# A change to a kernel

A Trainium2 kernel in raw Bass. Each change is traced through the code before it is run; then its result is given, and at the end why.

## The inputs

From the reference program:

~~~python
kernel_name = 'mk_hybrid_d1_jaxref_r4_1c4de5'
~~~

The reference program's inputs, by name, type and shape:

~~~text
L0_attn_a_x: float32 [1, 2048, 512]
L0_attn_a_w_project: float32 [1536, 512]
L0_attn_a_w_out: float32 [512, 512]
L0_attn_b_time_decay: float32 [512]
L0_attn_b_time_first: float32 [512]
L0_attn_b_time_mix_k: float32 [1, 1, 512]
L0_attn_b_time_mix_v: float32 [1, 1, 512]
L0_attn_b_time_mix_r: float32 [1, 1, 512]
L0_attn_b_key_w: float32 [512, 512]
L0_attn_b_value_w: float32 [512, 512]
L0_attn_b_receptance_w: float32 [512, 512]
L0_attn_b_output_w: float32 [512, 512]
L0_ffn_gate_w: float32 [512, 32]
L0_ffn_w_gate: float32 [32, 512, 352]
L0_ffn_w_up: float32 [32, 512, 352]
L0_ffn_w_down: float32 [32, 352, 512]
L0_ffn_sw_gate: float32 [512, 704]
L0_ffn_sw_up: float32 [512, 704]
L0_ffn_sw_down: float32 [704, 512]
~~~

## The kernel

This version passes the check below. Parts that the changes do not touch are left out, as marked.

~~~python
from contextlib import ExitStack
import numpy as np
import concourse.bass as bass
from concourse import mybir
F32 = mybir.dt.float32
F32R = mybir.dt.float32r
BF16 = mybir.dt.bfloat16
I32 = mybir.dt.int32
U32 = mybir.dt.uint32
ALU = mybir.AluOpType
ACT = mybir.ActivationFunctionType
AX = mybir.AxisListType
P = 128
T = 2048
D = 512
KD = D // P
NT = T // P
BT = 4
NB = NT // BT
BW = BT * P
NH = 16
HD = D // NH
# ... lines 23 to 25 left out
class Chain:
    def __init__(self, eng, sem):
        self.eng, self.sem, self.n = eng, sem, 0
    def step(self, instruction):
        instruction.then_inc(self.sem, 1)
        self.n += 1
    def wait(self):
        self.eng.wait_ge(self.sem, self.n)
    def link(self, instruction):
        self.step(instruction)
        self.wait()
# ... lines 37 to 39 left out
    def sem(self, name):
        self.sems.append(self.nc.alloc_semaphore(name=name))
        return self.sems[-1]
# ... lines 43 to 50 left out
class Norm:
# ... lines 52 to 62 left out
    def vector_stats(self, chain, b, x):
        v = chain.eng
        for t in range(BT):
            chain.step(v.bn_stats(self.stats[:, b, t, :], x[:, t, :]))
        chain.wait()
        for t in range(BT):
            chain.step(v.bn_aggr(self.mean_var[:, b, t, :], self.stats[:, b, t, :]))
        chain.wait()
        v.tensor_scalar(self.var[:, b, :], self.mean_var[:, b, :, 1], EPS, None, ALU.add).then_inc(self.var_ready, 1)
# ... lines 72 to 74 left out
    def vector_rstd(self, chain, b):
        v = chain.eng
        v.wait_ge(self.std_ready, b + 1)
        chain.link(v.reciprocal(self.r0[:, b, :], self.std[:, b, :]))
        chain.link(v.tensor_tensor(self.half[:, b, :], self.r0[:, b, :], self.r0[:, b, :], ALU.mult))
        chain.link(v.tensor_tensor(self.half[:, b, :], self.half[:, b, :], self.var[:, b, :], ALU.mult))
        chain.link(v.tensor_scalar(self.half[:, b, :], self.half[:, b, :], -0.5, 1.5, ALU.mult, ALU.add))
        chain.link(v.tensor_tensor(self.rstd[:, b, :], self.r0[:, b, :], self.half[:, b, :], ALU.mult))
    def vector_normalize(self, v, b, t, out, x):
        return v.tensor_scalar(out, x, self.mean_var[:, b, t, 0:1], self.rstd[:, b, t:t + 1],
                               ALU.subtract, ALU.mult)
# ... lines 86 to 90 left out
def stage_qkv(k, x, wqkv, ident, values, qk_hi, qk_lo):
    nc = k.nc
    with ExitStack() as s:
        def sb(name, shape, dt=F32):
            return s.enter_context(nc.sbuf_tensor(name, shape, dt))
# ... lines 96 to 103 left out
        p_turn = s.enter_context(nc.psum_tensor("a_p_turn", [P, 2, BW], F32))
# ... lines 105 to 109 left out
        steps = k.sem("a_vector_steps")
# ... lines 111 to 115 left out
        lo_ready = k.sem("a_lo_ready")
# ... lines 117 to 121 left out
        with nc.Block() as block:
            @block.sync
            def _(sp):
# ... lines 125 to 128 left out
                for b in range(NB):
                    for c in range(NQK):
# ... lines 131 to 133 left out
                        sp.wait_ge(lo_ready, n + 1)
# ... lines 135 to 141 left out
            def _(act):
                for b in range(NB):
                    norm.scalar_root(act, b)
                for b in range(NB):
                    for i in range(PER):
                        n = b * PER + i
                        act.wait_ge(product, n + 1)
                        if i < NQK:
# ... lines 150 to 152 left out
                            act.activation(hi[:, q % NS, :], p_mm[:, n % 4, :], ACT.Copy).then_inc(hi_ready, 1)
                        else:
                            t = b * BT + i - NQK
                            act.activation(values[:, t, :], p_mm[:, n % 4, :], ACT.Copy).then_inc(v_ready, 1)
            @block.vector
            def _(v):
                chain = Chain(v, steps)
# ... lines 160 to 169 left out
                for b in range(NB):
                    for c in range(NQK):
# ... lines 172 to 175 left out
                        v.tensor_tensor(lo[:, q % NS, :], p_mm[:, (b * PER + c) % 4, :], hi[:, q % NS, :].bitcast(F32), ALU.subtract).then_inc(lo_ready, 1)
            @block.tensor
            def _(pe):
# ... lines 179 to 189 left out
                for b in range(NB):
                    pe.wait_ge(xT_ready, (b + 1) * KD)
                    for i in range(PER):
                        n = b * PER + i
                        if n >= 4:
                            f = n - 4
                            fb, fi = f // PER, f % PER
                            if fi < NQK:
                                pe.wait_ge(lo_ready, fb * NQK + fi + 1)
# ... lines 199 to 208 left out
                        m.then_inc(product, 1)
def stage_attention(k, ident, values, qk_hi, qk_lo, shift_rows, heads_out):
    nc = k.nc
# ... lines 212 to 237 stand in the diff
        zeros_b = sb("b_zeros", [P, P], BF16)
        part_max = sb("b_part_max", [P, NT, 2])
        neg_max = sb("b_neg_max", [P, NT])
        shift = sb("b_shift", [P, 2, NT])
        shift_t = sb("b_shift_t", [2 * NT, P])
        out_t = sb("b_out_t", [KV, 2, BW])
        recip = sb("b_recip", [P, BT, 1])
        p_rows = s.enter_context(nc.psum_tensor("b_p_rows", [P, NROWB, UW], F32))
        p_cols = s.enter_context(nc.psum_tensor("b_p_cols", [P, NCOL, BW], F32))
        p_out = s.enter_context(nc.psum_tensor("b_p_out", [P, BW], F32))
        p_turn = s.enter_context(nc.psum_tensor("b_p_turn", [P, BW], F32))
        turned_out = p_turn[:, 0:BT * KV].rearrange("p (t c) -> p t c", t=BT)
        turned_shift = p_turn[0:2 * NT, BT * KV:BT * KV + P]
# ... lines 251 to 257 stand in the diff
        shift_ready = k.sem("b_shift_ready")
        shift_turned = k.sem("b_shift_turned")
        shift_copied = k.sem("b_shift_copied")
        shift_stored = k.sem("b_shift_stored")
        shift_loaded = k.sem("b_shift_loaded")
        cols_ready = k.sem("b_cols_ready")
        probs_ready = k.sem("b_probs_ready")
        probs_free = k.sem("b_probs_free")
        out_free = k.sem("b_out_free")
        out_turned = k.sem("b_out_turned")
# ... lines 268 to 273 stand in the diff
                chain = Chain(pool, blank)
                for i in range(2):
                    chain.link(pool.memset(k_stack[i][NPART:P, :].bitcast(F32), 1.0))
# ... lines 277 to 283 stand in the diff
                pool.affine_select(out=mask[:], in_=zeros_b[:], compare_op=ALU.is_ge, fill=MASKED,
# ... lines 285 to 290 stand in the diff
                def load_stacks(head, i):
                    for part, (q, kk) in enumerate(((qk_hi, qk_hi), (qk_hi, qk_lo), (qk_lo, qk_hi))):
                        dst = slice(part * HD, (part + 1) * HD)
                        sp.dma_start(q_stack[i][dst, :].bitcast(F32), q[bass.ds(head * HD, HD), :]).then_inc(loaded[i], 16)
                        sp.dma_start(k_stack[i][dst, :].bitcast(F32), kk[bass.ds(head * HD + D, HD), :]).then_inc(loaded[i], 16)
# ... lines 296 to 304 left out
                with sp.Fori(0, NH // 2) as r:
                    for i in range(2):
                        n = r * 2 + i
                        move_shift(n + 1, 1 - i)
                        sp.wait_ge(probs_free, (n + 1) * NSTEP + NPROB)
                        load_stacks((n + 2) % NH, i)
                for i in range(2):
                    sp.wait_ge(loaded[i], (NH // 2 + 1) * LOADED)
            @block.scalar
# ... lines 314 to 344 stand in the diff
                def reduce_unit(n, u):
                    t, half = units[u]
                    w = min((t + 1) * P - half * UW, UW)
                    v.wait_ge(rows_ready, n * NU + u + 1)
                    v.tensor_reduce(part_max[:, t, half:half + 1], p_rows[:, u % NROWB, 0:w], AX.X, ALU.max).then_inc(rows_free, 1)
                def head_shift(n):
                    v.wait_ge(rows_free, (n + 1) * NU + NROWB)
                    v.tensor_reduce(neg_max[:], part_max[:], AX.X, ALU.max, negate=True).then_inc(chain_max, 1)
                    v.wait_ge(chain_max, n * 2 + 1)
                    v.tensor_copy(shift[:, 0, :].bitcast(F32R), neg_max[:]).then_inc(chain_max, 1)
                    v.wait_ge(chain_max, n * 2 + 2)
# ... lines 356 to 364 stand in the diff
                for u in range(NU):
                    reduce_unit(0, u)
                head_shift(0)
                with v.Fori(0, NH // 2) as r:
                    for i in range(2):
                        n = r * 2 + i
# ... lines 371 to 379 stand in the diff
                pe.wait_ge(const, N_CONST)
                pe.sem_inc(probs_free, NPROB)
                def rows_unit(n, i, u):
                    t, half = units[u]
                    w = min((t + 1) * P - half * UW, UW)
                    pe.wait_ge(rows_free, n * NU + u + 1)
                    for c in range(0, w, BW):
                        cw = min(BW, w - c)
                        diagonal = half * UW + c + cw == (t + 1) * P
                        mm = pe.matmul(p_rows[:, u % NROWB, c:c + cw], q_stack[i][0:NPART, t * P:(t + 1) * P],
                                       k_stack[i][0:NPART, half * UW + c:half * UW + c + cw], start=True, stop=not diagonal)
                        if diagonal:
                            mm = pe.matmul(p_rows[:, u % NROWB, c + cw - P:c + cw], ident_b[:], mask[:], start=False, stop=True)
# ... lines 393 to 399 stand in the diff
                    d = max(kt - j * BT, 0) * P
                    mm = pe.matmul(p_cols[:, m % NCOL, 0:BW - d], k_stack[i][0:NROW, kt * P:(kt + 1) * P],
                                   q_stack[i][0:NROW, j * BW + d:(j + 1) * BW], start=True, stop=kt < j * BT)
                    if kt >= j * BT:
                        mm = pe.matmul(p_cols[:, m % NCOL, 0:P], ident_b[:], mask_t[:], start=False, stop=True)
                    mm.then_inc(cols_ready, 1)
                def products(n, i, m):
                    j, kt = steps[m]
# ... lines 408 to 416 stand in the diff
                    for t in range(BT):
                        mm = pe.transpose(turned_out[:, t, :], out_t[:, j % 2, t * P:(t + 1) * P], ident[0:KV, 0:KV])
                    mm.then_inc(out_turned, 1)
                pe.wait_ge(loaded[0], LOADED)
                for u in range(NU):
                    rows_unit(0, 0, u)
                turn_shift(0)
                with pe.Fori(0, NH // 2) as r:
                    for i in range(2):
                        n = r * 2 + i
                        pe.wait_ge(shift_loaded, (n + 1) * 16)
                        pe.wait_ge(v_head_ready, n + 1)
                        for m in range(NSTEP):
                            scores(n, i, m)
                            if m == FIRST:
# ... lines 432 to 443 stand in the diff
    nc = k.nc
    with ExitStack() as s:
        def sb(name, shape, dt=F32):
            return s.enter_context(nc.sbuf_tensor(name, shape, dt))
        w = sb("c_w", [P, KD, D])
        heads_t = sb("c_heads_t", [P, 2, KD, P])
        p_turn = s.enter_context(nc.psum_tensor("c_p_turn", [P, 2, KD, P], F32))
# ... lines 451 to 454 left out
        with nc.Block() as block:
# ... lines 456 to 460 left out
            def _(act):
                for t in range(NT):
# ... lines 463 to 465 left out
                    act.activation(heads_t[:, t % 2, :, :], p_turn[:, t % 2, :, :], ACT.Copy).then_inc(turned_copied, 1)
            @block.vector
            def _(v):
                v.wait_ge(x_loaded, 16)
                for t in range(NT):
                    v.wait_ge(product, t + 1)
                    v.tensor_tensor(resid[:, t, :], p_mm[:, t % 2, :], resid[:, t, :], ALU.add).then_inc(added, 1)
# ... lines 473 to 512 left out
class Dispatch:
    def __init__(self, k, scope, name):
        def sb(what, shape, dt):
            return scope.enter_context(k.nc.sbuf_tensor(f"{name}_{what}", shape, dt))
# ... lines 517 to 522 left out
def stage_router(k, name, ident, resid, gate_w, shared_up, shared_down, xn_rows, acc_rows, disp):
    nc = k.nc
    with ExitStack() as s:
        def sb(what, shape, dt=F32):
            return s.enter_context(nc.sbuf_tensor(f"{name}_{what}", shape, dt))
# ... lines 528 to 590 left out
        def sem(what):
            return k.sem(f"{name}_{what}")
        w_loaded, gate_loaded = sem("w_loaded"), sem("gate_loaded")
        consts, pool_steps, steps = sem("consts"), sem("pool_steps"), sem("vector_steps")
# ... lines 595 to 607 left out
        with nc.Block() as block:
# ... lines 609 to 629 left out
            def _(pool):
# ... lines 631 to 645 left out
                for b in range(NB):
                    for f in range(NF):
# ... lines 648 to 653 left out
                        pool.tensor_tensor(hidden[0:z, b % 2, f, :], act_gate[0:z, n % NG, :], up[0:z, n % NG, :], ALU.mult).then_inc(hidden_ready, 1)
                    for i in range(BT):
# ... lines 656 to 659 left out
                        pool.tensor_tensor(acc[:, t % 2, :], down[:, t % 2, :], resid[:, t, :], ALU.add).then_inc(acc_ready, 1)
            @block.scalar
            def _(act):
# ... lines 663 to 665 left out
                act.activation(score[:], top[:, :, 0:TOPK], ACT.Exp, scale=-1.0).then_inc(exp_ready, 1)
                for b in range(NB):
                    for f in range(NF):
# ... lines 669 to 675 left out
                        act.activation(up[0:z, n % NG, :], p_mm[0:z, 2 * (n % 2) + 1, :], ACT.Copy).then_inc(up_copied, 1)
                    for i in range(BT):
# ... lines 678 to 681 left out
                        act.activation(down[:, t % 2, :], p_down[:], ACT.Copy).then_inc(down_copied, 1)
            @block.vector
            def _(v):
                chain = Chain(v, steps)
# ... lines 686 to 701 left out
                for g in range(GROUPS):
                    rival = group_max[:, :, g:g + 1]
                    if g > 0:
                        chain.step(v.tensor_tensor(beaten[:, :, 0:g], rival.to_broadcast([P, NT, g]), group_max[:, :, 0:g], ALU.is_gt))
                    if g < GROUPS - 1:
                        chain.step(v.tensor_tensor(beaten[:, :, g + 1:GROUPS], rival.to_broadcast([P, NT, GROUPS - 1 - g]),
                                                   group_max[:, :, g + 1:GROUPS], ALU.is_ge))
                    chain.link(v.memset(beaten[:, :, g:g + 1], 0.0))
                    chain.link(v.tensor_tensor(rank[:], rank[:], beaten[:], ALU.add))
                chain.link(v.tensor_scalar(penalty[:], rank[:], GROUPS_KEPT - 0.5, LOWEST, ALU.is_gt, ALU.mult))
                chain.link(v.tensor_tensor(masked[:].rearrange("p t (g e) -> p t g e", g=GROUPS),
                                           logits[:].rearrange("p t (g e) -> p t g e", g=GROUPS),
                                           penalty[:].unsqueeze(3).to_broadcast([P, NT, GROUPS, EPG]), ALU.add))
# ... lines 715 to 717 left out
                for t in range(NT):
                    chain.step(v.max_index(top_id[:, t, :], top[:, t, :], masked[:, t, :]))
                chain.wait()
                chain.link(v.tensor_copy(top_idf[:], top_id[:]))
                for kk in range(TOPK):
                    chain.step(v.tensor_tensor(chosen[:, kk, :, :], iota_e[:].unsqueeze(1).to_broadcast([P, NT, E]),
                                               top_idf[:, :, kk:kk + 1].to_broadcast([P, NT, E]), ALU.is_equal))
                chain.wait()
                chain.link(v.tensor_tensor(taken[:], chosen[:, 0], chosen[:, 1], ALU.add))
                for kk in range(2, TOPK):
                    chain.link(v.tensor_tensor(taken[:], taken[:], chosen[:, kk], ALU.add))
                v.tensor_copy(taken_b[:], taken[:].rearrange("p t e -> p (t e)")).then_inc(taken_ready, 1)
                v.wait_ge(exp_ready, 1)
                chain.link(v.tensor_scalar(score[:], score[:], 1.0, None, ALU.add))
                chain.link(v.reciprocal(score[:], score[:]))
                chain.link(v.tensor_reduce(score_sum[:], score[:], AX.X, ALU.add))
                chain.link(v.reciprocal(score_sum[:], score_sum[:]))
                chain.link(v.tensor_tensor(weight[:], score[:], score_sum[:].unsqueeze(2).to_broadcast([P, NT, TOPK]), ALU.mult))
# ... lines 736 to 756 left out
                for n, (kk, t) in enumerate(hots):
# ... lines 758 to 761 left out
                    v.tensor_scalar(tile_hot[:, r, 0, :], iota_p[:], tile_of[:, kk, t:t + 1], token1[:, t:t + 1], ALU.is_equal, ALU.mult).then_inc(hot_ready, 1)
                    v.tensor_scalar(tile_hot[:, r, 1, :], iota_p[:], tile_of[:, kk, t:t + 1], weight[:, t, kk:kk + 1], ALU.is_equal, ALU.mult).then_inc(hot_ready, 1)
# ... lines 764 to 770 left out
                chain.step(v.tensor_scalar(disp.row_ids[:, 0:TILES], unfilled[:], -1.0, None, ALU.add))
                chain.link(v.tensor_scalar(ended[:], end[:], own_p[:], None, ALU.is_le))
                chain.link(v.tensor_reduce(of_tile[:, 0:1], ended[:], AX.X, ALU.add))
                chain.link(v.tensor_scalar(of_tile[:, 0:1], of_tile[:, 0:1], float(E - 1), None, ALU.min))
                chain.link(v.tensor_scalar(third_i[:], of_tile[:, 0:1], 171.0, None, ALU.mult))
                chain.link(v.tensor_scalar(third_i[:], third_i[:], 9, None, ALU.arith_shift_right))
                chain.link(v.tensor_copy(third_f[:], third_i[:]))
                chain.link(v.scalar_tensor_tensor(of_tile[:, 1:2], third_f[:], -float(SLOTS), of_tile[:, 0:1], ALU.mult, ALU.add))
                v.tensor_scalar(of_tile[:, 1:2], of_tile[:, 1:2], float(WORDS), None, ALU.mult).then_inc(column_ready, 1)
                v.wait_ge(row_ready, 1)
                chain.step(v.tensor_copy(disp.tile_expert[:, 0:TILES], p_table[0:1, 0:TILES]))
                chain.step(v.tensor_copy(disp.tile_slot[:, 0:TILES], p_table[0:1, TILES:2 * TILES]))
                chain.step(v.memset(disp.tile_expert[:, TILES:], 0))
                chain.step(v.memset(disp.tile_slot[:, TILES:], 0))
                chain.step(v.memset(disp.release[:], 1))
                chain.wait()
                assert PER_TURN == 4
                chain.link(v.tensor_scalar(disp.n_turns[:], end[0:1, E - 1:E], PER_TURN - 2.0, None, ALU.add))
                chain.link(v.tensor_scalar(disp.n_turns[:], disp.n_turns[:], 2, None, ALU.arith_shift_right))
                chain.link(v.tensor_scalar(disp.release[:, SLOTS:E], end[0:1, 0:E - SLOTS], 1.0, None, ALU.add))
# ... lines 791 to 850 left out
def stage_experts(k, name, ident, up_w, down_w, xn_rows, acc_rows, disp):
    nc = k.nc
    with ExitStack() as s:
        def sb(what, shape, dt=F32):
            return s.enter_context(nc.sbuf_tensor(f"{name}_{what}", shape, dt))
# ... lines 856 to 864 left out
        p_turn = s.enter_context(nc.psum_tensor(f"{name}_p_turn", [P, KD, P], F32))
# ... lines 866 to 869 left out
        def sem(what):
            return k.sem(f"{name}_{what}")
        consts, loaded, gathered, turned, rows_ready = sem("consts"), sem("loaded"), [sem(f"gathered{i}") for i in range(2)], sem("turned"), sem("rows_ready")
        products_ready, gate_ready, hidden_ready, hidden_turned, hidden_copied = sem("products_ready"), sem("gate_ready"), sem("hidden_ready"), sem("hidden_turned"), sem("hidden_copied")
        tiles_done, y_ready, y_free, added = sem("tiles_done"), sem("y_ready"), sem("y_free"), sem("added")
# ... lines 875 to 877 left out
        def number(eng, ap, most):
            return eng.value_load(ap, min_val=0, max_val=most)
        def turns(eng):
            return number(eng, disp.n_turns[0:1, 0:1], MAX_TURNS)
        with nc.Block() as block:
            @block.sync
            def _(sp):
                with sp.Fori(0, E) as e:
                    sp.wait_ge(tiles_done, number(sp, disp.release[0:1, bass.ds(e, 1)], TILES))
                    sp.sem_inc(slot_free, 1)
                    at = (e % SLOTS) * WORDS
                    sp.dma_start(ring[:, bass.ds(at, UP)], up_w[bass.ds(e, 1), :, :].rearrange("e p w -> (e p) w")).then_inc(loaded, 16)
                    sp.dma_start(ring[:, bass.ds(at + UP, (MC - 1) * D)].rearrange("p (c d) -> p c d", d=D),
                                 down_w[bass.ds(e, 1), 0:(MC - 1) * P, :].rearrange("e (c p) d -> p (e c) d", p=P)).then_inc(loaded, 16)
                    sp.dma_start(ring[0:MTAIL, bass.ds(at + UP + (MC - 1) * D, D)],
                                 down_w[bass.ds(e, 1), (MC - 1) * P:M, :].rearrange("e p d -> (e p) d")).then_inc(loaded, 16)
# ... lines 894 to 896 left out
            def _(pool):
                def gather(t, i):
                    pool.tensor_copy(ids_in[:, i:i + 1], disp.row_ids[:, bass.ds(t, 1)]).then_inc(ids_in_ready, 1)
                    pool.wait_ge(ids_in_ready, t + 1)
                    pool.sem_inc(gather_order, 1)
                    pool.indirect_dma_start(out=rows_in[:, i, :], out_offset=None, in_=xn_rows,
                                            in_offset=bass.IndirectOffsetOnAxis(ap=ids_in[:, i:i + 1].bitcast(U32), axis=0)).then_inc(gathered[i], 16)
                def add(t, i):
                    if not isinstance(t, int):
                        pool.wait_ge(added, t * 16)
                        pool.sem_inc(y_free, 1)
                    pool.tensor_copy(ids_out[:, i:i + 1], disp.row_ids[:, bass.ds(t, 1)]).then_inc(ids_out_ready, 1)
                    pool.wait_ge(ids_out_ready, t + 1)
                    pool.wait_ge(y_ready, t + 1)
                    pool.sem_inc(add_order, 1)
                    pool.indirect_dma_start(out=acc_rows, out_offset=bass.IndirectOffsetOnAxis(ap=ids_out[:, i:i + 1].bitcast(U32), axis=0),
                                            in_=y[:, i, :], in_offset=None, compute_op=ALU.add).then_inc(added, 16)
# ... lines 914 to 922 left out
                add(0, 0)
                with pool.Fori(0, MAX_TURNS) as r:
                    with pool.If(r < n_turns):
                        for q in range(PER_TURN):
# ... lines 927 to 929 left out
                            add(t, 1 - i)
# ... lines 931 to 937 left out
            def _(act):
                def copy_rows(t, i):
                    act.wait_ge(turned, t + 1)
                    act.activation(rows_t[:, i, :, :], p_turn[:], ACT.Copy).then_inc(rows_ready, 1)
# ... lines 942 to 944 left out
                def scale_y(t, i):
                    act.wait_ge(tiles_done, t + 2)
                    act.wait_ge(y_free, t + 1)
                    act.activation(y[:, i, :], p_y[:, i, :], ACT.Copy, scale=disp.row_weights[:, bass.ds(t, 1)]).then_inc(y_ready, 1)
# ... lines 949 to 952 left out
                with act.Fori(0, MAX_TURNS) as r:
# ... lines 954 to 962 left out
            def _(v):
                def multiply(t, i):
                    v.wait_ge(gate_ready, t + 1)
                    v.wait_ge(products_ready, 2 * t + 2)
                    v.tensor_tensor(hidden[:, i, 0:M], gate[:, i, :], p_up[:, i, 0:M], ALU.mult).then_inc(hidden_ready, 1)
# ... lines 968 to 974 left out
                with v.Fori(0, MAX_TURNS) as r:
# ... lines 976 to 981 left out
            def _(pe):
# ... lines 983 to 987 left out
                def up(t, i):
                    expert = number(pe, disp.tile_expert[0:1, bass.ds(t, 1)], E - 1)
                    at = number(pe, disp.tile_slot[0:1, bass.ds(t, 1)], (SLOTS - 1) * WORDS)
                    pe.wait_ge(loaded, (expert + 1) * LOADED)
                    pe.wait_ge(rows_ready, t + 1)
                    for g, p_g in enumerate((p_gate, p_up)):
                        for c in range(KD):
                            m = pe.matmul(p_g[:, i, 0:M], rows_t[:, i, c, :], ring[:, bass.ds(at + (c * 2 + g) * M, M)],
# ... lines 996 to 1002 left out
                def down(t, i):
                    at = number(pe, disp.tile_slot[0:1, bass.ds(t, 1)], (SLOTS - 1) * WORDS) + UP
                    pe.wait_ge(hidden_copied, t + 1)
                    for c in range(MC):
                        z = P if c < MC - 1 else MTAIL
                        m = pe.matmul(p_y[:, i, :], hidden_t[0:z, i, c, :], ring[0:z, bass.ds(at + c * D, D)],
# ... lines 1009 to 1016 left out
                with pe.Fori(0, MAX_TURNS) as r:
# ... lines 1018 to 1028 left out
def stage_rwkv(k, ident, x_rows, mixes, decay, first, w_kvr, w_out, out_rows):
    nc = k.nc
    K_, V_, R_ = range(3)
    with ExitStack() as s:
        def sb(what, shape, dt=F32):
            return s.enter_context(nc.sbuf_tensor(f"r_{what}", shape, dt))
# ... lines 1035 to 1045 left out
        pp = sb("pp", [P, KD, BW + 1])
        aa = sb("aa", [P, KD, BW + 1])
        bb = sb("bb", [P, KD, BW + 1])
# ... lines 1049 to 1051 left out
        peak = sb("peak", [P, KD, BW])
        e1 = sb("e1", [P, KD, BW])
        e2 = sb("e2", [P, KD, BW])
# ... lines 1055 to 1057 left out
        p_turn = s.enter_context(nc.psum_tensor("r_p_turn", [P, 2, BW], F32))
        p_mm = s.enter_context(nc.psum_tensor("r_p_mm", [P, 4, BW], F32))
        p_out = s.enter_context(nc.psum_tensor("r_p_out", [P, 2, D], F32))
        def sem(what):
            return k.sem(f"r_{what}")
        x_loaded, vec_loaded, w_loaded, wo_loaded = sem("x_loaded"), sem("vec_loaded"), sem("w_loaded"), sem("wo_loaded")
# ... lines 1064 to 1070 stand in the diff
        out_stored = [sem(f"out_stored{i}") for i in range(2)]
        x_tiles, out_tiles = rows(x_rows), rows(out_rows)
        NPROD = 3 * KD
        with nc.Block() as block:
# ... lines 1075 to 1096 left out
            def _(pool):
                chain = Chain(pool, pool_steps)
                for b in range(NB):
                    kb, vb = kvr[:, K_, b % 2], kvr[:, V_, b % 2]
# ... lines 1101 to 1108 stand in the diff
                    pool.wait_ge(scans_done, (b + 1) * 2 * KD)
# ... lines 1110 to 1118 stand in the diff
                def scale_mixes(b, j):
                    n = b * 3 + j
                    act.wait_ge(xT_ready, (b + 1) * (KD + 1))
                    if n >= NMIX:
                        act.wait_ge(product, (n - NMIX + 1) * KD)
                    for c in range(KD):
                        act.activation(mixed[:, n % NMIX, c, :], xT[:, b % 2, c, 1:BW + 1], ACT.Copy,
                                       scale=mix[:, j, c:c + 1]).then_inc(scaled, 1)
                def copy_products(b, j):
                    for c in range(KD):
                        n = b * NPROD + j * KD + c
                        act.wait_ge(product, n + 1)
                        if b >= 2 and c == 0:
                            act.wait_ge(y_ready, b - 1)
                        act.activation(kvr[:, j, b % 2, c, :], p_mm[:, n % 4, :], ACT.Exp if j == R_ else ACT.Copy,
                                       scale=-1.0 if j == R_ else 1.0).then_inc(copied, 1)
                def weights(b):
                    act.wait_ge(keep_exponent, (b + 1) * KD)
                    act.activation(keep[:], keep[:], ACT.Exp).then_inc(weights_ready, 1)
# ... lines 1138 to 1145 stand in the diff
                act.wait_ge(vec_loaded, 48)
                act.activation(w[:], w[:], ACT.Exp).then_inc(w_exp, 1)
                scale_mixes(0, K_)
                scale_mixes(0, V_)
# ... lines 1150 to 1168 left out
            def _(v):
                chain = Chain(v, steps)
# ... lines 1171 to 1184 left out
                def finish_mix(b, j):
                    n = b * 3 + j
                    for c in range(KD):
                        v.wait_ge(scaled, n * KD + c + 1)
                        v.scalar_tensor_tensor(mixed[:, n % NMIX, c, :], xT[:, b % 2, c, 0:BW], mix1[:, j, c:c + 1],
                                               mixed[:, n % NMIX, c, :], ALU.mult, ALU.add).then_inc(mixed_ready, 1)
                def recurrence_1(b):
                    kb = kvr[:, K_, b % 2]
                    if b == 0:
                        chain.step(v.memset(pp[:, :, 0:1], NEG))
# ... lines 1195 to 1201 stand in the diff
                    v.wait_ge(copied, b * NPROD + KD)
                    for c in range(KD):
                        v.tensor_tensor_scan(pp[:, c, 1:BW + 1], w[:, c:c + 1].to_broadcast([P, BW]), kb[:, c, :], pp[:, c, 0:1],
                                             ALU.add, ALU.max).then_inc(pp_ready, 1)
                    v.wait_ge(pp_ready, (b + 1) * KD)
                    if b >= 1:
                        v.wait_ge(y_ready, b)
                    for c in range(KD):
# ... lines 1210 to 1215 stand in the diff
                        v.tensor_tensor_scan(bb[:, c, 1:BW + 1], keep[:, c, :], take[:, c, :], bb[:, c, 0:1], ALU.mult, ALU.add).then_inc(scans_done, 1)
                    v.wait_ge(ev_ready, b + 1)
# ... lines 1218 to 1228 stand in the diff
                def add_out(b):
                    for t in range(b * BT, (b + 1) * BT):
                        v.wait_ge(out_ready, t + 1)
                        v.wait_ge(x_add_loaded[t % 2], 16 * (t // 2 + 1))
                        v.tensor_tensor(x_add[:, t % 2, :], p_out[:, t % 2, :], x_add[:, t % 2, :], ALU.add).then_inc(out_added, 1)
                front(0)
                v.wait_ge(w_exp, 1)
                chain.step(v.tensor_scalar(w[:], w[:], -1.0, None, ALU.mult))
                chain.step(v.tensor_scalar(mix1[:], mix[:], -1.0, 1.0, ALU.mult, ALU.add))
                chain.wait()
                finish_mix(0, K_)
                finish_mix(0, V_)
                for b in range(NB + 1):
                    if b < NB:
# ... lines 1243 to 1248 stand in the diff
                        finish_mix(b + 1, K_)
                    if b >= 1:
                        recurrence_2(b - 1)
                    if b + 1 < NB:
# ... lines 1253 to 1259 stand in the diff
                    pe.wait_ge(normed, (b + 1) * BT)
                    for c in range(KD):
                        n = b * KD + c
# ... lines 1263 to 1277 left out
                def output(b):
                    pe.wait_ge(y_ready, b + 1)
                    for i in range(BT):
                        t = b * BT + i
                        if t >= 2:
                            pe.wait_ge(out_added, t - 1)
                        for c in range(KD):
                            m = pe.matmul(p_out[:, t % 2, :], y[:, c, i * P:(i + 1) * P], wo[:, c, :], start=(c == 0), stop=(c == KD - 1))
                        m.then_inc(out_ready, 1)
                turn(0)
                pe.wait_ge(w_loaded, 16)
                pe.wait_ge(wo_loaded, 16)
                for b in range(NB):
# ... lines 1291 to 1300 stand in the diff
def lay_ffn(inputs):
    a = {n: np.asarray(inputs["L0_ffn_" + n]) for n in ("gate_w", "w_gate", "w_up", "w_down", "sw_gate", "sw_up", "sw_down")}
    pair = np.stack([a["w_gate"], a["w_up"]], 2)
# ... lines 1304 to 1326 left out
def build(nc, x, w_project, w_attn_out, gate_w, shared_up, shared_down, expert_up, expert_down,
          mixes, decay, first, w_kvr, w_rwkv_out, out):
    x2, out2 = x.rearrange("b t d -> (b t) d"), out.rearrange("b t d -> (b t) d")
    with ExitStack() as ctx:
# ... lines 1331 to 1333 left out
        ident = ctx.enter_context(nc.sbuf_tensor("ident", [P, P], F32))[:]
# ... lines 1335 to 1346 left out
        def attention(resid):
            with ExitStack() as s:
                values = s.enter_context(nc.sbuf_tensor("values", [P, NT, D], F32))
                stage_qkv(k, x2, w_project, ident, values, qk_hi, qk_lo)
                k.end_stage()
                heads = s.enter_context(nc.sbuf_tensor("heads", [P, NT, D], F32))
                stage_attention(k, ident, values, qk_hi, qk_lo, shift_rows, heads)
# ... lines 1354 to 1397 left out
~~~

## The check

Each version is built for the chip and then run in the instruction-level simulator with its race detector on. The run must end, and the outputs must be finite and agree with the reference within bounds. A version can fail by a data race, a semaphore race, a deadlock, NaN or inf, wrong values, a read of memory that it has not written, or a refusal by the build. The simulator fills memory that was never written with NaN and refuses most reads of bytes that still belong to an earlier tile.

## Change 1, to the kernel above

~~~diff
--- before.py
+++ after.py
@@ -212,26 +212,30 @@
     SCALE = HD ** -0.5
     NPART = 3 * HD
     NROW = NPART + 2
-    HV = HD + 1
+    HV = 2 * HD + 1
     KV = 3 * HD
     UW = 2 * BW
     units = [(t, u) for t in range(NT) for u in range(-(-(t + 1) * P // UW))]
     steps = [(j, kt) for j in range(NB) for kt in range((j + 1) * BT)]
     last_step = [m for m, (j, kt) in enumerate(steps) if kt == (j + 1) * BT - 1]
     NU, NSTEP = len(units), len(steps)
-    NPROB, NCOL, NROWB = 4, 2, 2
+    NPROB, NCOL, NROWB = 8, 2, 2
+    LAG = 3
     assert NSTEP % NPROB == 0 and NSTEP % NCOL == 0 and NU % NROWB == 0
-    FIRST, SPARE = 6, 6
+    FIRST, SPARE = 6, 8
     unit_at = [FIRST + n * (NSTEP - FIRST - SPARE) // NU for n in range(NU)]
     units_of = lambda m: [n for n in range(NU) if unit_at[n] == m]
-    turn_at = {last_step[j] + 3: j for j in range(NB - 1)}
+    turn_at = {last_step[j] + LAG + 3: j for j in range(NB - 1)}
     with ExitStack() as s:
         def sb(name, shape, dt=F32):
             return s.enter_context(nc.sbuf_tensor(name, shape, dt))
         q_stack = [sb(f"b_q_stack{i}", [P, T], F32R) for i in range(2)]
         k_stack = [sb(f"b_k_stack{i}", [P, T], F32R) for i in range(2)]
-        v_head = [sb(f"b_v_head{i}", [P, NT, HV]) for i in range(2)]
+        v_head = [sb(f"b_v_head{i}", [P, NT, HV], F32R) for i in range(2)]
         probs = sb("b_probs", [P, NPROB, BW])
+        probs_hi = sb("b_probs_hi", [P, NPROB, BW], F32R)
+        probs_lo = sb("b_probs_lo", [P, NPROB, BW], F32R)
+        head_sum = sb("b_head_sum", [P, BT, HD])
         mask = sb("b_mask", [P, P], BF16)
         mask_t = sb("b_mask_t", [P, P], BF16)
         ident_b = sb("b_ident", [P, P], BF16)
@@ -251,7 +255,9 @@
         blank = k.sem("b_blank")
         const = k.sem("b_const_ready")
         loaded = [k.sem(f"b_stack_loaded{i}") for i in range(2)]
-        v_head_ready = k.sem("b_v_head_ready")
+        v_hi_ready, v_head_ready = k.sem("b_v_hi_ready"), k.sem("b_v_head_ready")
+        lo_ready = [k.sem("b_lo_ready_even"), k.sem("b_lo_ready_odd")]
+        summed = k.sem("b_summed")
         rows_ready = k.sem("b_rows_ready")
         rows_free = k.sem("b_rows_free")
         chain_max = k.sem("b_max_steps")
@@ -268,6 +274,14 @@
         turned_free = k.sem("b_turned_free")
         recip_ready = k.sem("b_recip_ready")
         LOADED = 6 * 16
+        def width(m):
+            j, kt = steps[m]
+            return BW - max(kt - j * BT, 0) * P
+        def take_low_probs(eng, n, m):
+            q, w = m % NPROB, width(m)
+            eng.wait_ge(probs_ready, n * NSTEP + m + 1)
+            eng.tensor_tensor(probs_lo[:, q, 0:w], probs[:, q, 0:w], probs_hi[:, q, 0:w].bitcast(F32),
+                              ALU.subtract).then_inc(lo_ready[m % 2], 1)
         with nc.Block() as block:
             @block.gpsimd
             def _(pool):
@@ -277,7 +291,7 @@
                 chain.link(pool.memset(out_t[:], 0.0))
                 chain.link(pool.memset(zeros_b[:], 0.0))
                 for i in range(2):
-                    pool.memset(v_head[i][:, :, HD:HV], 1.0).then_inc(const, 1)
+                    pool.memset(v_head[i][:, :, 2 * HD:HV].bitcast(F32), 1.0).then_inc(const, 1)
                 pool.memset(part_max[:], LOWEST).then_inc(const, 1)
                 pool.affine_select(out=ident_b[:], in_=zeros_b[:], compare_op=ALU.not_equal, fill=1.0,
                                    base=0, pattern=[[-1, P]], channel_multiplier=1).then_inc(const, 1)
@@ -285,6 +299,19 @@
                                    base=0, pattern=[[-1, P]], channel_multiplier=1).then_inc(const, 1)
                 pool.affine_select(out=mask_t[:], in_=zeros_b[:], compare_op=ALU.is_ge, fill=MASKED,
                                    base=0, pattern=[[1, P]], channel_multiplier=-1).then_inc(const, 1)
+                def take_low_values(n, i):
+                    pool.wait_ge(v_hi_ready, n + 1)
+                    pool.tensor_tensor(v_head[i][:, :, HD:2 * HD], values[:, :, bass.ds((n % NH) * HD, HD)],
+                                       v_head[i][:, :, 0:HD].bitcast(F32), ALU.subtract).then_inc(v_head_ready, 1)
+                take_low_values(0, 0)
+                with pool.Fori(0, NH // 2) as r:
+                    for i in range(2):
+                        n = r * 2 + i
+                        for m in range(NSTEP):
+                            if m % 2 == 1:
+                                take_low_probs(pool, n, m)
+                            if m == NPROB:
+                                take_low_values(n + 1, 1 - i)
             N_CONST = 6
             @block.sync
             def _(sp):
@@ -314,31 +341,32 @@
             def _(act):
                 act.wait_ge(const, N_CONST)
                 def take_values(n, i):
-                    act.activation(v_head[i][:, :, 0:HD], values[:, :, bass.ds((n % NH) * HD, HD)], ACT.Copy).then_inc(v_head_ready, 1)
+                    act.activation(v_head[i][:, :, 0:HD], values[:, :, bass.ds((n % NH) * HD, HD)], ACT.Copy).then_inc(v_hi_ready, 1)
                 def copy_shift(n):
                     act.wait_ge(shift_turned, n + 1)
                     act.activation(shift_t[:], turned_shift, ACT.Copy).then_inc(shift_copied, 1)
+                def copy_out(n, j):
+                    act.wait_ge(probs_free, n * NSTEP + last_step[j] + 1 + NPROB)
+                    act.activation(out_t[0:HV, j % 2, :], p_out[0:HV, :], ACT.Copy).then_inc(out_free, 1)
                 act.sem_inc(out_free, 1)
                 take_values(0, 0)
                 copy_shift(0)
                 with act.Fori(0, NH // 2) as r:
                     for i in range(2):
                         n = r * 2 + i
-                        for m, (j, kt) in enumerate(steps):
-                            w = BW - max(kt - j * BT, 0) * P
+                        for m in range(NSTEP):
+                            if m - LAG - 1 in last_step:
+                                copy_out(n, last_step.index(m - LAG - 1))
+                            q, w = m % NPROB, width(m)
                             act.wait_ge(cols_ready, n * NSTEP + m + 1)
                             act.wait_ge(probs_free, n * NSTEP + m + 1)
-                            act.activation(probs[:, m % NPROB, 0:w], p_cols[:, m % NCOL, 0:w], ACT.Exp,
-                                           scale=SCALE).then_inc(probs_ready, 1)
+                            act.activation(probs[:, q, 0:w], p_cols[:, m % NCOL, 0:w], ACT.Exp, scale=SCALE)
+                            act.activation(probs_hi[:, q, 0:w], p_cols[:, m % NCOL, 0:w], ACT.Exp, scale=SCALE).then_inc(probs_ready, 1)
                             if m == NPROB - 1:
                                 take_values(n + 1, 1 - i)
-                            if m - 1 in last_step:
-                                jj = last_step.index(m - 1)
-                                act.wait_ge(probs_free, n * NSTEP + m + NPROB)
-                                act.activation(out_t[0:HV, jj % 2, :], p_out[0:HV, :], ACT.Copy).then_inc(out_free, 1)
-                        act.wait_ge(probs_free, (n + 1) * NSTEP + NPROB)
-                        act.activation(out_t[0:HV, (NB - 1) % 2, :], p_out[0:HV, :], ACT.Copy).then_inc(out_free, 1)
-                        copy_shift(n + 1)
+                            if m == NSTEP - 2:
+                                copy_shift(n + 1)
+                        copy_out(n, NB - 1)
             @block.vector
             def _(v):
                 v.wait_ge(const, N_CONST)
@@ -356,9 +384,13 @@
                     v.tensor_tensor(shift[:, 1, :], neg_max[:], shift[:, 0, :], ALU.subtract).then_inc(shift_ready, 1)
                 def head_out(n, j):
                     v.wait_ge(out_turned, n * NB + j + 1)
-                    v.reciprocal(recip[:], turned_out[:, :, HD:HV]).then_inc(recip_ready, 1)
+                    v.reciprocal(recip[:], turned_out[:, :, 2 * HD:HV]).then_inc(recip_ready, 1)
+                    v.tensor_copy(head_sum[:], turned_out[:, :, HD:2 * HD]).then_inc(summed, 1)
+                    v.wait_ge(summed, (n * NB + j) * 2 + 1)
+                    v.tensor_tensor(head_sum[:], head_sum[:], turned_out[:, :, 0:HD], ALU.add).then_inc(summed, 1)
+                    v.wait_ge(summed, (n * NB + j) * 2 + 2)
                     v.wait_ge(recip_ready, n * NB + j + 1)
-                    v.tensor_tensor(heads_out[:, j * BT:(j + 1) * BT, bass.ds(n * HD, HD)], turned_out[:, :, 0:HD],
+                    v.tensor_tensor(heads_out[:, j * BT:(j + 1) * BT, bass.ds(n * HD, HD)], head_sum[:],
                                     recip[:].to_broadcast([P, BT, HD]), ALU.mult).then_inc(turned_free, 1)
                 v.sem_inc(rows_free, NROWB)
                 v.sem_inc(turned_free, 1)
@@ -371,9 +403,12 @@
                         for m in range(NSTEP):
                             for u in units_of(m):
                                 reduce_unit(n + 1, u)
+                            if m % 2 == 0:
+                                take_low_probs(v, n, m)
+                            if m == unit_at[NU - 1] + 1:
+                                head_shift(n + 1)
                             if m in turn_at:
                                 head_out(n, turn_at[m])
-                        head_shift(n + 1)
                         head_out(n, NB - 1)
             @block.tensor
             def _(pe):
@@ -393,7 +428,7 @@
                     mm.then_inc(rows_ready, 1)
                 def turn_shift(n):
                     pe.wait_ge(shift_ready, n + 1)
-                    pe.wait_ge(turned_free, n * NB if not isinstance(n, int) else 1)
+                    pe.wait_ge(turned_free, 1 if isinstance(n, int) else n * NB)
                     pe.transpose(turned_shift, shift[:].rearrange("p a t -> p (a t)"), ident).then_inc(shift_turned, 1)
                 def scores(n, i, m):
                     j, kt = steps[m]
@@ -408,9 +443,11 @@
                     d = max(kt - j * BT, 0) * P
                     if kt == 0:
                         pe.wait_ge(out_free, n * NB + j + 1)
-                    pe.wait_ge(probs_ready, n * NSTEP + m + 1)
-                    pe.matmul(p_out[0:HV, d:BW], v_head[i][:, kt, :], probs[:, m % NPROB, 0:BW - d],
-                              start=(kt == 0), stop=(m in last_step)).then_inc(probs_free, 1)
+                    pe.wait_ge(lo_ready[m % 2], n * (NSTEP // 2) + m // 2 + 1)
+                    for part in (probs_hi, probs_lo):
+                        mm = pe.matmul(p_out[0:HV, d:BW], v_head[i][:, kt, :], part[:, m % NPROB, 0:BW - d],
+                                       start=(kt == 0 and part is probs_hi), stop=(m in last_step and part is probs_lo))
+                    mm.then_inc(probs_free, 1)
                 def turn_out(n, j):
                     pe.wait_ge(out_free, n * NB + j + 2)
                     pe.wait_ge(turned_free, n * NB + j + 1)
@@ -432,12 +469,14 @@
                                 pe.wait_ge(loaded[1 - i], (r + 1 + i) * LOADED)
                             for u in units_of(m):
                                 rows_unit(n + 1, 1 - i, u)
-                            if m > 0:
-                                products(n, i, m - 1)
+                            if m >= LAG:
+                                products(n, i, m - LAG)
+                            if m == NSTEP - 3:
+                                turn_shift(n + 1)
                             if m in turn_at:
                                 turn_out(n, turn_at[m])
-                        products(n, i, NSTEP - 1)
-                        turn_shift(n + 1)
+                        for m in range(NSTEP - LAG, NSTEP):
+                            products(n, i, m)
                         pe.wait_ge(shift_copied, n + 2)
                         turn_out(n, NB - 1)
 def stage_attn_out(k, x, wo, ident, heads, resid):
@@ -1064,7 +1103,7 @@
         steps, w_exp, normed, turned, xT_ready = sem("vector_steps"), sem("w_exp"), sem("normed"), sem("turned"), sem("xT_ready")
         scaled, mixed_ready, product, copied = sem("scaled"), sem("mixed_ready"), sem("product"), sem("copied")
         pp_ready, keep_exponent, peak_ready = sem("pp_ready"), sem("keep_exponent"), sem("peak_ready")
-        take_exponent, e_exponents, ev_ready, weights_ready, e_ready = sem("take_exponent"), sem("e_exponents"), sem("ev_ready"), sem("weights_ready"), sem("e_ready")
+        take_exponent, e1_exponent, e2_exponent, ev_ready, weights_ready, e_ready = sem("take_exponent"), sem("e1_exponent"), sem("e2_exponent"), sem("ev_ready"), sem("weights_ready"), sem("e_ready")
         scans_done, fraction_ready, y_ready, pool_steps = sem("scans_done"), sem("fraction_ready"), sem("y_ready"), sem("pool_steps")
         out_ready, out_added = sem("out_ready"), sem("out_added")
         x_add_loaded = [sem(f"x_add_loaded{i}") for i in range(2)]
@@ -1101,8 +1140,9 @@
                     pool.wait_ge(pp_ready, (b + 1) * KD)
                     pool.tensor_tensor(take[:], kb, pp[:, :, 1:BW + 1], ALU.subtract).then_inc(take_exponent, 1)
                     pool.wait_ge(peak_ready, (b + 1) * KD)
-                    pool.tensor_tensor(e1[:], pp[:, :, 0:BW], peak[:], ALU.subtract).then_inc(e_exponents, 1)
-                    pool.tensor_tensor(e2[:], kb, peak[:], ALU.subtract).then_inc(e_exponents, 1)
+                    if b >= 1:
+                        pool.wait_ge(y_ready, b)
+                    pool.tensor_tensor(e2[:], kb, peak[:], ALU.subtract).then_inc(e2_exponent, 1)
                     pool.wait_ge(weights_ready, 2 * (b + 1))
                     pool.wait_ge(copied, b * NPROD + 2 * KD)
                     pool.tensor_tensor(ev[:], take[:], vb, ALU.mult).then_inc(ev_ready, 1)
@@ -1110,9 +1150,7 @@
                     pool.wait_ge(e_ready, (b + 1) * (KD + 1))
                     chain.step(pool.tensor_tensor(keep[:], e1[:], aa[:, :, 0:BW], ALU.mult))
                     chain.step(pool.tensor_tensor(ev[:], e2[:], vb, ALU.mult))
-                    chain.step(pool.tensor_tensor(peak[:], e1[:], bb[:, :, 0:BW], ALU.mult))
                     chain.wait()
-                    pool.tensor_tensor(peak[:], peak[:], e2[:], ALU.add).then_inc(fraction_ready, 1)
                     pool.tensor_tensor(keep[:], keep[:], ev[:], ALU.add).then_inc(fraction_ready, 1)
             @block.scalar
             def _(act):
@@ -1138,8 +1176,9 @@
                     act.wait_ge(take_exponent, b + 1)
                     act.activation(take[:], take[:], ACT.Exp).then_inc(weights_ready, 1)
                 def e_weights(b):
-                    act.wait_ge(e_exponents, 2 * (b + 1))
+                    act.wait_ge(e1_exponent, b + 1)
                     act.activation(e1[:], e1[:], ACT.Exp).then_inc(e_ready, 1)
+                    act.wait_ge(e2_exponent, b + 1)
                     for c in range(KD):
                         act.activation(e2[:, c, :], e2[:, c, :], ACT.Exp, bias=u[:, c:c + 1]).then_inc(e_ready, 1)
                 norm.scalar_root(act, 0)
@@ -1195,7 +1234,7 @@
                         chain.step(v.memset(aa[:, :, 0:1], 0.0))
                         chain.step(v.memset(bb[:, :, 0:1], 0.0))
                     else:
-                        v.wait_ge(fraction_ready, 2 * b)
+                        v.wait_ge(fraction_ready, b)
                         for carry in (pp, aa, bb):
                             chain.step(v.tensor_copy(carry[:, :, 0:1], carry[:, :, BW:BW + 1]))
                     chain.wait()
@@ -1210,6 +1249,8 @@
                         v.scalar_tensor_tensor(peak[:, c, :], kb[:, c, :], u[:, c:c + 1], pp[:, c, 0:BW], ALU.add, ALU.max).then_inc(peak_ready, 1)
                     for c in range(KD):
                         v.scalar_tensor_tensor(keep[:, c, :], pp[:, c, 0:BW], w[:, c:c + 1], pp[:, c, 1:BW + 1], ALU.add, ALU.subtract).then_inc(keep_exponent, 1)
+                    v.wait_ge(peak_ready, (b + 1) * KD)
+                    v.tensor_tensor(e1[:], pp[:, :, 0:BW], peak[:], ALU.subtract).then_inc(e1_exponent, 1)
                 def recurrence_2(b):
                     v.wait_ge(weights_ready, 2 * (b + 1))
                     for c in range(KD):
@@ -1218,11 +1259,15 @@
                     for c in range(KD):
                         v.tensor_tensor_scan(aa[:, c, 1:BW + 1], keep[:, c, :], ev[:, c, :], aa[:, c, 0:1], ALU.mult, ALU.add).then_inc(scans_done, 1)
                 def recurrence_3(b):
-                    v.wait_ge(fraction_ready, 2 * b + 1)
+                    v.wait_ge(scans_done, (2 * b + 1) * KD)
+                    v.wait_ge(e_ready, (b + 1) * (KD + 1))
+                    v.wait_ge(e2_exponent, b + 1)
+                    chain.link(v.tensor_tensor(peak[:], e1[:], bb[:, :, 0:BW], ALU.mult))
+                    chain.link(v.tensor_tensor(peak[:], peak[:], e2[:], ALU.add))
                     v.wait_ge(copied, (b + 1) * NPROD)
                     chain.link(v.scalar_tensor_tensor(peak[:], kvr[:, R_, b % 2], 1.0, peak[:], ALU.add, ALU.mult))
                     chain.link(v.reciprocal(peak[:], peak[:]))
-                    v.wait_ge(fraction_ready, 2 * b + 2)
+                    v.wait_ge(fraction_ready, b + 1)
                     if b >= 1:
                         v.wait_ge(out_ready, b * BT)
                     v.tensor_tensor(y[:], keep[:], peak[:], ALU.mult).then_inc(y_ready, 1)
@@ -1243,6 +1288,8 @@
                         finish_mix(b, R_)
                     if b + 1 < NB:
                         front(b + 1)
+                    if b >= 2:
+                        add_out(b - 2)
                     if b >= 1:
                         recurrence_1(b - 1)
                     if b + 1 < NB:
@@ -1253,7 +1300,7 @@
                         finish_mix(b + 1, V_)
                     if b >= 1:
                         recurrence_3(b - 1)
-                        add_out(b - 1)
+                add_out(NB - 1)
             @block.tensor
             def _(pe):
                 def turn(b):
@@ -1291,10 +1338,11 @@
                     project(b, K_)
                     if b + 1 < NB:
                         turn(b + 1)
+                    if b >= 2:
+                        output(b - 2)
                     project(b, V_)
                     project(b, R_)
-                    if b >= 1:
-                        output(b - 1)
+                output(NB - 2)
                 output(NB - 1)
 def on_partitions(w):
     return np.ascontiguousarray(w.reshape(-1, P, w.shape[-1]).transpose(1, 0, 2))
~~~

### Trace

1. Hunks in order.
- Constants: `HV` 33→65, `NPROB` 4→8, new `LAG = 3`, `SPARE` 6→8, `turn_at` moved later by `LAG`; `NCOL` stays 2.
- Buffers: `v_head` becomes F32R and 65 wide; `probs_hi`, `probs_lo` and `head_sum` are added.
- Semaphores: `v_hi_ready`, a pair `lo_ready`, and `summed`.
- Helpers `width` and `take_low_probs`.
- Pool: the ones column moves to 64; Pool gets the low halves of values and the odd-step low halves of probabilities.
- Scalar: two Exp per step, `copy_out` moved to `last_step + LAG + 1`, `copy_shift` at step 38.
- Vector: even-step low halves, `head_out` sums two column groups, `head_shift` moved into the loop.
- Tensor: `turn_shift` guard rewritten, `products` does two matmuls and waits on `lo_ready`, and runs three steps behind `scores`.
- Recurrence stage: `e_exponents` is split, `e1` and the denominator move to Vector, `fraction_ready` counts one per block, `add_out` and `output` run later.

2. Constants. `steps` has 4+8+12+16 = 40 entries, so `NSTEP` = 40, and `last_step` = [3, 11, 23, 39]. `NU` = 8·1+8·2 = 24. 40 is a multiple of 8 and of 2, and 24 of 2, so the assert holds. `unit_at[23]` = 6 + 23·26//24 = 30, and `turn_at` = {9:0, 17:1, 29:2}. PSUM: `p_rows` takes 4 banks, `p_cols` 2, `p_out` 1 and `p_turn` 1, all eight.

3. `v_head`. Does the high copy overwrite a head still in use? `take_values(n + 1, 1 - i)` runs at m = 7, after `act.wait_ge(probs_free, n * NSTEP + 8)`. `pe.sem_inc(probs_free, NPROB)` gave 8, so 40n products are finished, all of head n-1. Pool then waits `v_hi_ready` for n+2 and writes columns 32:64; PE waits `v_head_ready` for n+1. The ones column is written under `const`, which still counts 2+1+3 = 6. Ordered.

4. Low probabilities. Slot m%8 is rewritten only after `probs_free` reaches 40n+m+1, that is, after product m-8, which itself read `probs_lo`. Each parity has its own semaphore with 20 increments a head; PE waits for 20n + m//2 + 1. For n=1, m=5 that is 23, the third odd increment of the second head. Counts agree. The first Exp carries no increment; `probs_ready` comes from the second. ScalarE is a strict FIFO, but whether the detector takes the later completion as covering the first write is left open here.

5. `p_out`. `copy_out(n, 0)` at m=7 waits for `probs_free` 40n+3+1+8, so product 3 is done. PE at kt == 0 waits `out_free` n·4+j+1, one per copied block plus the initial 1. Only the high part at kt == 0 has `start`, over all 512 columns; the low part accumulates. 65 partitions are written and read, and `out_t` rows up to 96 were zeroed. Whether an F32R stationary operand of 65 columns is legal, the Trainium skill does not say.

6. `p_turn`. `turn_shift(n + 1)` at m=37 waits `turned_free` 4(n+1); the initial 1, 4n earlier heads' outputs and this head's three give exactly that. Vector's `head_shift` at m=31 follows unit 23 at m=30 and precedes it. `copy_shift` at Scalar step 38 then needs that transpose, which PE issues at step 37. No circular wait shows.

7. `p_cols`. Who protects a score bank from being overwritten before Exp has read it? In `scores`, the lines from the diff context and the kernel join without a gap (`j, kt = steps[m]` is line 399, `d = max(...)` line 400): two matmuls and `mm.then_inc(cols_ready, 1)`. There is no wait in it. In the head loop, before the step loop, only `shift_loaded` and `v_head_ready` are waited on.

8. In the old code the guard lay in the removed line `pe.wait_ge(probs_ready, n * NSTEP + m + 1)` inside `products`, called as `products(n, i, m - 1)`. At trip m this waited for exp m-1; scores(m+1) then wrote bank (m+1)%2, the bank exp m-1 had read. One step of lag matched `NCOL` = 2.

9. With the new loop, trip by trip for n=0, i=0:
- m=0: scores writes bank 0, `cols_ready` 1. `m >= LAG` is false, so no product.
- m=1: scores writes bank 1. No product.
- m=2: scores writes bank 0 with `start=True`. Between m=0 and here PE executes no wait: `FIRST` = 6, no unit falls before step 6, and no turn does.
- Scalar: the two activations for m=0 read `p_cols[:, 0, 0:w]` after `cols_ready` ≥ 1. Nothing PE has waited on follows from their `probs_ready` increment.

So scores(2) on TensorE and the Exp pair of step 0 on ScalarE touch the same bank and quadrants with no order between them.

10. Does anything later restore order? At trip 10, PE has last waited, in `products(n, i, 6)` at m=9, for `lo_ready[0]` at 20n+4, which follows exp 6. Scores(10) overwrites bank 0, last read by exp 8. The units' `rows_free` waits reach Vector's reductions; Vector runs its step-m low half only after the step-m reductions, so `rows_free` for a unit at 10 lies behind low 8 on Vector. That wait belongs to `rows_unit`, issued after scores(10). A reduction of the previous trip reaches exp 6 through low 6 or, at the nearest, exp 8 only when it has come after low 8. The early trips m = 2 have no such path at all. The tail products 37 to 39 order scores(0) and scores(1) of the next head after the previous head's exps, but its scores(2) is again free.

11. Consequence on the machine: PE can run scores 0, 1, 2, 3 back to back, while Scalar performs two Exps of 512 columns per step. Scores 2 can land before exp 0 has read, giving wrong probabilities, and the Trainium skill's PSUM page names any TensorE write with a ScalarE access in the same bank and quadrant at once as a collision that hardware does not arbitrate. The detector needs only the missing order.

12. Recurrence stage, briefly. Vector writes `e1` after `peak_ready`; block b's rewrite comes after `fraction_ready` ≥ b, when Pool has read the old `e1`. `e2` on Pool waits `y_ready` ≥ b, which follows Vector's last read of it. `add_out` runs for 0, 1, 2 at b = 2, 3, 4, then 3; `output` for 0, 1, then 2 and 3, matching. This stage comes after attention in any case.

13. Weighing. The missing order on `p_cols` is present on every schedule, from the third step of the first head, before any later stage and before the output comparison. Wrong values would follow from the same fault but are met later; F32R legality of 65 columns is the remaining doubt. The forecast is a data race on the score banks.

Verdict before the run: it fails with a data race (chance of passing: 4 in 100).

### Result

The version failed with a data race.

~~~text
PsumBankConflict: PSUM bank conflict (core 0): Activation READ(b_p_cols) and the earlier PE WRITE(b_p_cols) both use PSUM bank 4, partitions 0-31, and nothing orders them: the earlier instruction is PE instruction #319 and engine Activation is only synchronized with PE instructions through #315.
Prior Instruction I-2535 :  PE Matmult out=[dt.float32@b_p_cols_set:[[1024, 128], [1, 128]]] in=[dt.bfloat16@b_mask_t_set:[[128, 128], [1, 128]], dt.bfloat16@b_ident_set:[[128, 128], [1, 128]]] start_tensor_calc=False stop_tensor_calc=True tile_size=(128, 128) tile_position=(0, 0)  update:S[b_cols_ready]++1
Current Instruction I-1261 : ACT Activation wait:S[b_probs_free]>=R[Activation_tmp_1257] out=[dt.float32@b_probs_set:[[4096, 128], [1, 512]]] in=[dt.float32@b_p_cols_set:[[1024, 128], [1, 512]], 0, 0.1767766952966369, 0] func=ActivationFunctionType.Exp 
~~~

## Trying a fix

Steps 7 to 9 found this fault: PE #319 is the mask matmul of `scores` at m=2, rewriting `b_p_cols` bank 4, while the Exp of step 0, which `cols_ready` ties to PE only through #315, still reads it. `scores` must itself wait for the Exp pair `NCOL` steps back.

~~~diff
--- before.py
+++ after.py
@@ -434,4 +434,6 @@
                     j, kt = steps[m]
                     d = max(kt - j * BT, 0) * P
+                    if m >= NCOL:
+                        pe.wait_ge(probs_ready, n * NSTEP + m - NCOL + 1)
                     mm = pe.matmul(p_cols[:, m % NCOL, 0:BW - d], k_stack[i][0:NROW, kt * P:(kt + 1) * P],
                                    q_stack[i][0:NROW, j * BW + d:(j + 1) * BW], start=True, stop=kt < j * BT)
~~~

The wait puts every score write from m=2 on behind the second Exp of step m-2, and the first Exp precedes it on Scalar. Steps 0 and 1 of a later head stay ordered by the tail products' `lo_ready` waits. Exp m-2 needs only product m-10 and copies whose products come earlier, so no circular wait appears. The risks left are the uncounted first Exp, the 65-column F32R operand and a fault hidden in the recurrence stage. Chance of passing: 80 in 100.

The patched version passed the check.

The pass confirms that the new wait in `scores` supplies the missing order. The patched version was not run on a chip. The patch cures the fault and keeps the lag of three; it gives up score writes two or more steps ahead of the oldest unfinished Exp pair, which two banks cannot hold. The wait could also stand in the step loop before `scores(n, i, m)`. The forecast's "needs only product m-10" is false: Exp m-2 also waits, through `cols_ready`, for `scores` m-2, issued earlier, and Exp 0 of each head comes after a `copy_shift`, which waits for a transpose that PE also issued earlier.

## Why change 1 failed

The Trainium skill's PSUM page gives the deciding rule: two engines on one bank and quadrant need an order. Before the change, the `probs_ready` wait in `products`, one step behind `scores`, supplied it for both banks. A chip could be harmed: exp 0 could read scores of step 2, and that page says a collision raises an error and returns wrong data.

The trace in hindsight. The trace's forecast was right. Step 9 decided it, with step 8 naming the lost guard.

Step 10 is false in "PE has last waited, in `products(n, i, 6)` at m=9": `turn_at` holds 9, so `turn_out(n, 0)` follows with waits of its own. Its `out_free` wait reaches only exp 6, because `copy_out(n, 0)` comes before exp 7, so the conclusion holds. Step 10 is also false in "`rows_free` for a unit at 10 lies behind low 8 on Vector": unit 4, the one at step 10, waits only for the reduction of unit 2, which Vector runs at step 8 before low 8, so it reaches low 6; the wait comes after `scores(10)` either way.

Step 11 is false in "two Exps of 512 columns per step": the widths at steps 0 to 3 are 512, 384, 256 and 128.

Step 12's "This stage comes after attention in any case" rests on left-out lines.

The patched version keeps the 65-column F32R operand and the uncounted first Exp, so the check accepts both; the chip is not thereby settled.

To carry over. When a software pipeline's lag grows, check each buffer whose depth matched the old lag: a wait moved or removed with the consumer may have been the only thing that kept the producer from rewriting a slot still being read.
